# A change to a kernel

A Trainium2 kernel in raw Bass. Each change is traced through the code before it is run; then its result is given, and at the end why.

## The inputs

From the reference program:

~~~python
kernel_name = 'mk_seq_postln_d1_jaxref_r4_0fdc2e'
_drawn_inputs = setup_inputs
def setup_inputs(seed: int=0):
    np.random.seed(seed)
    _w = jnp.asarray
    def _L0_attn_setup():
        import jax, jax.numpy as jnp
        import numpy as np
        LN_EPS = 1e-05
        def _phi(x):
            return jax.nn.elu(x) + 1.0
        key = jax.random.key(seed)
        ks = jax.random.split(key, 5)
        B, N, D = (4, 2048, 256)
        s = 1.0 / np.sqrt(D)
        return {'H': jax.random.normal(ks[0], (B, N, D), dtype=jnp.float32), 'W_qkv': jax.random.normal(ks[1], (3 * D, D), dtype=jnp.float32) * s, 'b_qkv': jax.random.normal(ks[2], (3 * D,), dtype=jnp.float32) * 0.01, 'W_proj': jax.random.normal(ks[3], (D, D), dtype=jnp.float32) * s, 'b_proj': jax.random.normal(ks[4], (D,), dtype=jnp.float32) * 0.01, 'gamma': jnp.ones((D,), dtype=jnp.float32), 'beta': jnp.zeros((D,), dtype=jnp.float32)}
    _L0_attn_in = _L0_attn_setup()
    def _L0_ffn_setup():
        import jax, jax.numpy as jnp
        import numpy as np
        B, S, H = (4, 512, 256)
        E = 8
        GS = 2
        NG = E // GS
        F = int(H * 4 * (2.0 / 3.0))
        key = jax.random.key(seed)
        ks = jax.random.split(key, 7)
        sc_h = 1.0 / np.sqrt(H)
        sc_f = 1.0 / np.sqrt(F)
        return {'x': jax.random.normal(ks[0], (B, S, H), dtype=jnp.float32), 'Wr': jax.random.normal(ks[1], (H, E), dtype=jnp.float32) * sc_h, 'br': jnp.zeros((E,), dtype=jnp.float32), 'W_up': jax.random.normal(ks[2], (NG, H, F), dtype=jnp.float32) * sc_h, 'b_up': jax.random.normal(ks[3], (NG, F), dtype=jnp.float32) * 0.01, 'W_down': jax.random.normal(ks[4], (E, F, H), dtype=jnp.float32) * sc_f, 'b_down': jax.random.normal(ks[5], (E, H), dtype=jnp.float32) * 0.01}
    _L0_ffn_in = _L0_ffn_setup()
    _d = {'L0_attn_H': _L0_attn_in['H'], 'L0_attn_W_qkv': _L0_attn_in['W_qkv'], 'L0_attn_b_qkv': _L0_attn_in['b_qkv'], 'L0_attn_W_proj': _L0_attn_in['W_proj'], 'L0_attn_b_proj': _L0_attn_in['b_proj'], 'L0_attn_gamma': _L0_attn_in['gamma'], 'L0_attn_beta': _L0_attn_in['beta'], 'L0_ffn_Wr': _L0_ffn_in['Wr'], 'L0_ffn_br': _L0_ffn_in['br'], 'L0_ffn_W_up': _L0_ffn_in['W_up'], 'L0_ffn_b_up': _L0_ffn_in['b_up'], 'L0_ffn_W_down': _L0_ffn_in['W_down'], 'L0_ffn_b_down': _L0_ffn_in['b_down']}
    _x0 = _d['L0_attn_H']
    _d['L0_attn_H'] = jax.random.normal(jax.random.fold_in(jax.random.key(seed), 1), (1, 4096, 256), dtype=_x0.dtype)
    del _x0
    return _d
def setup_inputs(seed=0):
    import zlib
    import numpy as np
    out = dict(_drawn_inputs(seed))
    spreads = {'L0_attn_gamma': (1.0, 0.2), 'L0_attn_beta': (0.0, 0.1), 'L0_ffn_br': (0.0, 0.1)}
    factors = {'L0_ffn_b_up': 25.214, 'L0_ffn_b_down': 8.0}
    for name, (base, spread) in spreads.items():
        noise = np.random.default_rng([zlib.crc32(name.encode()), seed]).standard_normal(out[name].shape)
        drawn = base * np.exp(spread * noise) if base else spread * noise
        out[name] = jnp.asarray(drawn.astype(out[name].dtype))
    for name, factor in factors.items():
        out[name] = (out[name] * factor).astype(out[name].dtype)
    return out
~~~

## The kernel

This version passes the check below. Parts that the changes do not touch are left out, as marked.

~~~python
from contextlib import ExitStack
import numpy as np
import concourse.bass as bass
from concourse import mybir
P = 128
ALU = mybir.AluOpType
ACT = mybir.ActivationFunctionType
AX = mybir.AxisListType
F32 = mybir.dt.float32
BF16 = mybir.dt.bfloat16
I32 = mybir.dt.int32
N = 4096
D = 256
C = D // P
HEADS = 16
HD = D // HEADS
HH = HEADS // C
TB = 4
BLK = TB * P
NT = N // P
NB = NT // TB
E = 8
GS = 2
G = E // GS
F = int(D * 4 * (2.0 / 3.0))
FT = -(-F // P)
FR = F - (FT - 1) * P
KSEL = N // E
KT = KSEL // P
EPS = 1e-5
ROW = D + E
HC = D + 2
CH = 2 * P
NCH = N // CH
BITS = 30
RB = 2
ROUNDS = BITS // RB
CAND = (1 << RB) - 1
C_ID, C_HEAD, C_SAME, C_BEFORE, C_IOTA = (P * i for i in range(5))
C_HEAD8 = 5 * P
C_FOUR = C_HEAD8 + HH
C_TILE = C_FOUR + KT
C_PART = C_TILE + NT
C_HALF = C_PART + 1
C_EPS = C_HALF + TB
C_NEG = C_EPS + TB
C_PICK = C_NEG + TB
C_ALL = C_PICK + P
R_BK, R_BP, R_GAMMA, R_BETA = (D * i for i in range(4))
R_BR = 4 * D
R_ALL = R_BR + E
PER = N // 2 // P
PARTS = 3
HALF = PER // TB
def constants():
# ... lines 56 to 71 left out
    return c, np.tile(np.array(steps, np.int32), (P, 1))
def build(nc, x, xt, xtq, wqkv, bq, bv, wp, rows, wr, wup, bup, wdn, cst, steps, out):
    with ExitStack() as ctx:
        def sb(name, shape, dt=F32):
            return ctx.enter_context(nc.sbuf_tensor(name, shape, dt))
        def sem(name):
            return ctx.enter_context(nc.semaphore(name))
        table = nc.dram_tensor("table", [N, ROW], F32, kind="Internal").ap()
        ysum = nc.dram_tensor("ysum", [N, D], F32, kind="Internal").ap()
        ps = ctx.enter_context(nc.psum_tensor("ps", [P, 8, 512], F32))
        cs = sb("cs", [P, C_ALL])
# ... lines 83 to 89 left out
        bup_s = sb("bup_s", [P, G, FT])
        h_all = sb("h_all", [P, NT, HC])
        ht_all = sb("ht_all", [P, C, N])
        heads = sb("heads", [P, NT, D])
        early = heads[:].rearrange("p t d -> p (t d)")
# ... lines 95 to 145 left out
        mid = dead[:, 0:FT * KSEL].rearrange("p (f k) -> p f k", f=FT)
# ... lines 147 to 149 left out
        idp = sb("idp", [P, 2 * KT])
        idx = sb("idx", [P, 2, KT], I32)
        idx_add = sb("idx_add", [P, KT], I32)
        gate = sb("gate", [P, 2, KT])
        wup_s = sb("wup_s", [P, C, F])
        wdn_s = sb("wdn_s", [P, FT, D])
        xg = sb("xg", [P, KT, ROW])
        xgt = sb("xgt", [P, C, KSEL])
        yb = sb("yb", [P, KT, D])
        fst = sb("fst", [P, 2, 6])
        fmv = sb("fmv", [P, 2, TB, 2])
        fve = sb("fve", [P, 2, TB])
        frs = sb("frs", [P, 2, TB])
        fnm = sb("fnm", [P, 2, TB])
        s_stood = sem("s_stood")
        s_keyw = sem("s_keyw")
        s_wts = sem("s_wts")
        s_ring = [sem(f"s_ring{i}") for i in range(2)]
        s_h = [sem(f"s_h{i}") for i in range(2)]
        s_ht = sem("s_ht")
        s_x2b = sem("s_x2b")
        s_ones = sem("s_ones")
        s_kmm = sem("s_kmm")
# ... lines 173 to 234 left out
        s_xt = sem("s_xt")
        s_umm = sem("s_umm")
        s_mid = sem("s_mid")
        s_midone = sem("s_midone")
        s_dmm = sem("s_dmm")
        s_y = sem("s_y")
        s_idadd = sem("s_idadd")
        s_add = sem("s_add")
        s_ybfree = sem("s_ybfree")
        s_yin = [sem(f"s_yin{i}") for i in range(2)]
        s_fst = sem("s_fst")
        s_fmv = sem("s_fmv")
        s_fve = sem("s_fve")
        s_frs = sem("s_frs")
        s_fnm = sem("s_fnm")
        s_fin = sem("s_fin")
        s_out = [sem(f"s_out{i}") for i in range(2)]
        ident = cs[:, C_ID:C_ID + P]
        table_t = table.rearrange("(s p) c -> p s c", p=P)
        ysum_t = ysum.rearrange("(s p) c -> p s c", p=P)
        out_t = out.rearrange("(s p) c -> p s c", p=P)
        x_t = x.rearrange("(s p) c -> p s c", p=P)
        xt_t = xt.rearrange("(c p) n -> p c n", p=P)
        xtq_t = xtq.rearrange("(c p) n -> p c n", p=P)
        block = ctx.enter_context(nc.Block())
        def pair_steps(eng, step):
            for j in range(4):
                step(0, j, "first")
            with eng.Fori(1, NB // 2 - 1) as i:
                for j in range(4):
                    step(i, j, "loop")
            for j in range(4):
                step(NB // 2 - 1, j, "last")
            for j in range(2):
                step(NB // 2, j, "drain")
# ... lines 270 to 280 left out
        def attends(kind):
            return kind in ("attend", "begin", "second", "both", "attended")
        def prefetches(kind):
            return kind in ("attend", "begin", "second", "both")
        def has_row(kind, t, lag):
            return {"attend": False, "begin": t >= lag, "second": TB + t >= lag,
                    "drain": t < lag, "end": TB + t < lag}.get(kind, True)
        def stand(eng, semaphore, value):
            eng.wait_ge(semaphore, value)
            eng.sem_inc(s_stood, 1)
        def has(kind, t, lag):
            return {"first": t >= lag, "drain": t < lag}.get(kind, True)
        @block.sync
        def _(sp):
            sp.dma_start(wqkv_s[:, :, D:2 * D], wqkv.rearrange("(c p) e -> p c e", p=P)[:, :, D:2 * D]).then_inc(s_keyw, 16)
            sp.dma_start(rw[:], rows).then_inc(s_keyw, 16)
            def load_block(i, half):
                b = 2 * i + half
                cols = bass.ds(b * BLK, BLK)
                sp.dma_start(ht_ring[:, half], xt_t[:, :, cols]).then_inc(s_ring[half], 16)
                sp.dma_start(h_all[:, bass.ds(b * TB, TB), 0:D], x_t[:, bass.ds(b * TB, TB), :]).then_inc(s_h[half], 16)
# ... lines 302 to 313 left out
            def load_queries(b):
                cols = bass.ds(b * BLK, BLK)
                sp.dma_start(ht_all[:, :, cols], xtq_t[:, :, cols]).then_inc(s_ht, 16)
# ... lines 317 to 322 left out
            with sp.Fori(1, NB) as b:
                stand(sp, s_ht, 16 * b)
                load_queries(b)
            def load_up(g):
                sp.dma_start(wup_s[:], wup[bass.ds(g, 1)].rearrange("g (c p) f -> p (g c) f", p=P)).then_inc(s_wup, 16)
            def load_down(e):
                full = (FT - 1) * P
                sp.dma_start(wdn_s[:, 0:FT - 1, :],
                             wdn[bass.ds(e, 1), 0:full, :].rearrange("g (f p) d -> p (g f) d", p=P)).then_inc(s_wdn, 16)
                sp.dma_start(wdn_s[0:FR + 1, FT - 1:FT, :],
                             wdn[bass.ds(e, 1), full:F + 1, :].rearrange("g p d -> p g d")).then_inc(s_wdn, 16)
            load_up(0)
            load_down(0)
            def store(m, u):
                stand(sp, s_x1, TB * m + (u + 1 + TB))
                tile = TB * m + u
                sp.dma_start(table_t[:, bass.ds(tile, 1), 0:D], x1[:, u:u + 1, :]).then_inc(s_x1out[u], 16)
                sp.dma_start(ysum_t[:, bass.ds(tile, 1), :], x1[:, u:u + 1, :]).then_inc(s_x1out[u], 16)
            def regroup(row, t):
                sp.dma_start(att[:, t % TB:t % TB + 1, :], heads[:, bass.ds(row, 1), :]).then_inc(s_attin[t % TB], 16)
            def move(n, t, kind):
                row = TB * (n - HALF) + t
# ... lines 345 to 350 left out
                if has_row(kind, t, 0) and not (kind == "last" and t > 0):
                    if kind == "attended" and t == TB - 3:
                        sp.wait_ge(s_att, NT + 2)
                    if kind != "begin" or t > 0:
                        stand(sp, s_turnmm, row)
                    regroup(row + 3, t + 3)
            for t in range(TB):
                sp.sem_inc(s_x1out[t], 32)
            tile_steps(sp, move)
            sp.wait_ge(s_prob, 1)
            with nc.allow_non_contiguous_dma(reason="eight probabilities a token"):
                sp.dma_start(table_t[:, :, D:ROW], prob[:]).then_inc(s_probout, 16)
            for e in range(1, GS):
                sp.wait_ge(s_dmm, KT * e)
                load_down(e)
            with sp.Fori(1, G) as g:
                stand(sp, s_umm, GS * FT * g)
                load_up(g)
                for k in range(GS):
                    stand(sp, s_dmm, GS * KT * g + KT * k)
                    load_down(GS * g + k)
            sp.wait_ge(s_ybfree, E + 1)
            with sp.Fori(0, NB // 2) as i:
                for half in range(2):
                    tiles = bass.ds((2 * i + half) * TB, TB)
                    sp.dma_start(h_all[:, tiles, 0:D], ysum_t[:, tiles, :]).then_inc(s_yin[half], 16)
                    stand(sp, s_yin[half], 16 * i + 16)
            with sp.Fori(0, NB // 2) as i:
                for half in range(2):
                    b = 2 * i + half
                    tiles = bass.ds(b * TB, TB)
                    stand(sp, s_fin, TB * b + 3 * TB)
                    sp.dma_start(out_t[:, tiles, :], h_all[:, tiles, 0:D]).then_inc(s_out[half], 16)
                    stand(sp, s_out[half], 16 * i + 16)
        @block.tensor
        def _(pe):
            def keys(i, j, kind):
                bank = j % 2
                if has(kind, j, 0):
                    if j % 2 == 0:
                        pe.wait_ge(s_ring[j // 2], 16 * i + 16)
                    pe.wait_ge(s_kx, 4 * i + (j + 1))
                    for u in range(2):
                        for c in range(C):
                            at = (2 * (j % 2) + u) * P
                            mm = pe.matmul(ps[:, bank, u * D:(u + 1) * D], ht_ring[:, j // 2, c, at:at + P],
                                           wqkv_s[:, c, D:2 * D], start=(c == 0), stop=(c == C - 1))
                    mm.then_inc(s_kmm, 1)
                if has(kind, j, 2):
                    back = j - 2
                    pe.wait_ge(s_key, 4 * i + (back + 1))
                    if j % 2 == 0:
                        if j == 0:
                            pe.wait_ge(s_h[1], 16 * i)
                        else:
                            pe.wait_ge(s_h[0], 16 * i + 16)
                    for u in range(2):
                        for c in range(C):
                            begins = kind == "first" and back == 0 and u == 0
                            ends_ = kind == "drain" and j == 1 and u == 1
                            mm = pe.matmul(ps[:, 2 + c, 0:HC], key[:, back % 4, u, c * P:(c + 1) * P],
                                           h_all[:, bass.ds(i * 8 + (2 * back + u), 1), :].rearrange("p a h -> p (a h)"),
                                           start=begins, stop=ends_, skip_group_check=True)
                    mm.then_inc(s_khmm, 1)
            def queries(n, m):
                for c in range(C):
                    mm = pe.matmul(ps[:, m, :], wqkv_s[:, c, m * P:(m + 1) * P], ht_all[:, c, bass.ds(n * BLK, BLK)],
                                   start=(c == 0), stop=(c == C - 1))
                mm.then_inc(s_qmm, 1)
# ... lines 420 to 442 left out
            def tokens(n, t, kind):
                row = TB * (n - HALF) + t
                turns = 0
                if has_row(kind, t, 0) or has_row(kind, t, 5):
                    pe.wait_ge(s_turned, row + 1)
                if has_row(kind, t, 0):
                    pe.wait_ge(s_attin[t], 16 * (n - HALF) + 16)
                    for c in range(C):
                        mm = pe.transpose(ps[:, 4, c * P:(c + 1) * P], att[:, t, c * P:(c + 1) * P], ident)
                    turns = 1
                if has_row(kind, t, 5):
                    pe.wait_ge(s_x1, row - 4 + TB)
                    for c in range(C):
                        mm = pe.transpose(ps[:, 4, D + c * P:D + (c + 1) * P], x1[:, (t - 5) % TB, c * P:(c + 1) * P], ident)
                    turns = 1
                if turns:
                    mm.then_inc(s_turnmm, 1)
                if has_row(kind, t, 6):
                    pe.wait_ge(s_turned, row + 1)
                    for c in range(C):
                        mm = pe.matmul(ps[:, 7, bass.ds((row - 6) * E, E)], turned[:, (t - 1) % TB, C + c, :], wr_s[:, c, :],
                                       start=(c == 0), stop=(c == C - 1))
                    mm.then_inc(s_lmm, 1)
                if has_row(kind, t, 1):
                    pe.wait_ge(s_turned, row + 1)
                    pe.wait_ge(s_zg, row)
                    bank = ps[:, 5 + (t - 1) % 2, 0:D]
                    pe.matmul(bank, pick_parts[:], bp_parts[:], start=True, stop=False)
                    for c in range(C):
                        mm = pe.matmul(bank, turned[:, (t - 1) % TB, c, :], wp_s[:, c, :], start=False, stop=(c == C - 1))
                    mm.then_inc(s_zmm, 1)
                if attends(kind):
                    if t % 2 == 0:
                        pe.wait_ge(s_q, 2 * n + (t // 2 + 1))
                    pe.wait_ge(s_att, TB * n + (t + 1))
                    for c in range(C):
                        mm = pe.matmul(ps[:, 2 + t % 2, c * (P + HH):(c + 1) * (P + HH)], qt[:, c, t * P:(t + 1) * P],
                                       kvk[:, c, :], start=True, stop=True)
                    mm.then_inc(s_amm, 1)
                if prefetches(kind) and t < C:
                    pe.wait_ge(s_qread, C * n + (t + 1))
                    if t == 0:
                        pe.wait_ge(s_ht, 16 * n + 32)
                    queries(n + 1, t)
# ... lines 487 to 505 left out
            def lists(e):
                pe.wait_ge(s_hot, e + 1)
                for s in range(NT):
                    mm = pe.matmul(ps[:, 6, 0:2 * KT], hot[:, s, :], pay[:, s].rearrange("p w k -> p (w k)"),
                                   start=(s == 0), stop=(s == NT - 1))
                mm.then_inc(s_idmm, 1)
            def turn(e):
                pe.wait_ge(s_gat, 16 * KT * e + 16 * KT)
                for c in range(C):
                    for k in range(KT):
                        mm = pe.transpose(ps[:, 2 + c, k * P:(k + 1) * P], xg[:, k, c * P:(c + 1) * P], ident)
                mm.then_inc(s_xtmm, 1)
            def expert(g, k, last):
                e = GS * g + k
                if not last:
                    lists(e + 1)
                pe.wait_ge(s_xt, C * e + C)
                if k == 0:
                    pe.wait_ge(s_wup, 16 * g + 16)
                for f in range(FT):
                    width = P if f < FT - 1 else FR
                    pe.wait_ge(s_mid, e * FT + (f + 1))
                    for c in range(C):
                        mm = pe.matmul(ps[0:width, f % 2, :], wup_s[:, c, f * P:f * P + width], xgt[:, c, :],
                                       start=(c == 0), stop=(c == C - 1))
                    mm.then_inc(s_umm, 1)
                if not last:
                    turn(e + 1)
                pe.wait_ge(s_wdn, 32 * e + 32)
                for j in range(KT):
                    pe.wait_ge(s_y, e * KT + (j + 1))
                    for f in range(FT):
                        rows_ = P if f < FT - 1 else FR + 1
                        if j == 0:
                            pe.wait_ge(s_mid, e * FT + (f + 3))
                        mm = pe.matmul(ps[:, 4 + j % 2, 0:D], mid[0:rows_, f, j * P:(j + 1) * P], wdn_s[0:rows_, f, :],
                                       start=(f == 0), stop=(f == FT - 1))
                    mm.then_inc(s_dmm, 1)
# ... lines 544 to 552 left out
        def _(dve):
            dve.memset(h_all[:, :, D:HC], 1.0).then_inc(s_ones, 1)
            dve.sem_inc(s_kx, 2)
            def keys(i, j, kind):
                if has(kind, j, 0):
                    dve.wait_ge(s_kmm, 4 * i + (j + 1))
                    if kind != "first" or j >= 2:
                        dve.wait_ge(s_key, 4 * i + (j - 1))
                    dve.tensor_tensor(kx[:, j % 2, :].rearrange("p (u d) -> p u d", u=2),
                                      ps[:, j % 2, :].rearrange("p (u d) -> p u d", u=2),
                                      rw[:, R_BK:R_BK + D].unsqueeze(1).to_broadcast([P, 2, D]), ALU.add).then_inc(s_kx, 1)
                if has(kind, j, 1):
                    dve.wait_ge(s_kexp, 4 * i + j)
                    b = (j - 1) % 2
                    dve.scalar_tensor_tensor(out=key[:, (j - 1) % 4].rearrange("p u d -> p (u d)"), in0=kx[:, b, :], scalar=0.0,
                                             in1=kexp[:, b, :], op0=ALU.max, op1=ALU.add).then_inc(s_key, 1)
                if kind in ("loop", "last"):
                    double(4 * i + (j - 4))
            def double(pair):
                dve.wait_ge(s_khmm, pair + 1)
                tiles = h_all[:, bass.ds(2 * pair, 2), 0:D]
                dve.scalar_tensor_tensor(out=tiles, in0=tiles, scalar=2.0,
                                         in1=rw[:, R_BETA:R_BETA + D].unsqueeze(1).to_broadcast([P, 2, D]),
                                         op0=ALU.mult, op1=ALU.add).then_inc(s_x2b, 1)
# ... lines 577 to 606 left out
            def make_q(n, half):
                cols = slice(half * BLK // 2, (half + 1) * BLK // 2)
                if half == 0:
                    dve.wait_ge(s_qread, C * n + C)
                dve.scalar_tensor_tensor(out=qt[:, :, cols], in0=qexp[:, :, cols], scalar=1.0, in1=qrel[:, :, cols],
                                         op0=ALU.min, op1=ALU.add).then_inc(s_q, 1)
            def tokens(n, t, kind):
                tile = TB * (n - HALF) + t
                if has_row(kind, t, 3):
                    u = (t - 3) % TB
                    dve.wait_ge(s_rs, tile - 2)
                    dve.wait_ge(s_zg, tile)
                    dve.wait_ge(s_x1, tile - 2)
                    dve.scalar_tensor_tensor(out=us[:, u, :], in0=zg[:, u, :], scalar=rstd[:, u:u + 1],
                                             in1=h_all[:, bass.ds(tile - 3, 1), 0:D].rearrange("p a d -> p (a d)"),
                                             op0=ALU.mult, op1=ALU.add).then_inc(s_us, 1)
                    dve.wait_ge(s_us, tile - 2)
                    dve.bn_stats(st[:, 1, :], us[:, u, :]).then_inc(s_st2, 1)
                if attends(kind):
                    dve.wait_ge(s_amm, TB * n + (t + 1))
                    bank = ps[:, 2 + t % 2, 0:C * (P + HH)].rearrange("p (c w) -> p c w", c=C)
                    dve.tensor_scalar(den[:, t].rearrange("p (c h) -> p c h", c=C), bank[:, :, P:P + HH], 1e-6, None,
                                      ALU.max).then_inc(s_den, 1)
                    dve.wait_ge(s_den, 2 * TB * n + (2 * t + 1))
                    dve.reciprocal(rden[:, t, :], den[:, t, :]).then_inc(s_den, 1)
                if has_row(kind, t, 3):
                    stand(dve, s_st2, tile - 2)
                    dve.bn_aggr(mv2[:, (t - 3) % TB, :], st[:, 1, :]).then_inc(s_mv2, 1)
                if attends(kind):
                    w = 0 if kind == "attend" else 1
                    j = bass.ds(TB * (n - HALF * w) + t, 1)
                    dve.wait_ge(s_den, 2 * TB * n + (2 * t + 2))
                    dve.tensor_tensor(heads[:, PER * w:PER * (w + 1), :].rearrange("p (c h) (j d) -> p c h j d", c=C, j=PER)[:, :, :, j, :].rearrange("p c h j d -> p c h (j d)"),
                                      bank[:, :, 0:P].rearrange("p c (h d) -> p c h d", h=HH),
                                      rden[:, t, :].rearrange("p (c h) -> p c h", c=C).unsqueeze(3).to_broadcast([P, C, HH, HD]),
                                      ALU.mult).then_inc(s_att, 1)
                if prefetches(kind) and t >= TB // 2:
                    make_q(n + 1, t - TB // 2)
                if has_row(kind, t, 1):
                    u = (t - 1) % TB
                    bank = ps[:, 5 + u % 2, 0:D]
                    dve.wait_ge(s_zmm, tile)
                    dve.bn_stats(st[:, 0, :], bank).then_inc(s_st, 1)
                    stand(dve, s_st, tile)
                    dve.bn_aggr(mv[:, u, :], st[:, 0, :]).then_inc(s_mv, 1)
                    dve.wait_ge(s_mv, tile)
                    dve.scalar_tensor_tensor(out=zg[:, u, :], in0=bank, scalar=mv[:, u, 0:1], in1=rw[:, R_GAMMA:R_GAMMA + D],
                                             op0=ALU.subtract, op1=ALU.mult).then_inc(s_zg, 1)
# ... lines 655 to 702 left out
            dve.wait_ge(s_pick, 4)
            dve.tensor_tensor(junk[:, 1, :], junk[:, 0, :], equal[:], ALU.mult).then_inc(s_pick, 1)
            dve.wait_ge(s_pick, 5)
            dve.tensor_tensor(chosen[:], junk[:, 1, :], above[:], ALU.add).then_inc(s_pick, 1)
            dve.wait_ge(s_pick, 6)
            dve.tensor_tensor_scan(place[:], chosen[:], chosen[:], 0.0, ALU.add, ALU.max).then_inc(s_sel, 1)
            dve.wait_ge(s_tot, ROUNDS + 2)
            dve.tensor_copy(ends[:, 3:4], ps[:, 1, 0:1]).then_inc(s_pick, 1)
            dve.wait_ge(s_pick, 7)
            dve.scalar_tensor_tensor(out=scan[:], in0=place[:], scalar=ends[:, 3:4], in1=chosen[:],
                                     op0=ALU.add, op1=ALU.mult).then_inc(s_pick, 1)
            dve.wait_ge(s_pickmm, 1)
            dve.tensor_scalar(slot_i[:], ps[:, 0, 0:CH], -1.0, None, ALU.add).then_inc(s_slot, 1)
            dve.wait_ge(s_slot, 1)
            dve.tensor_scalar(part_i[:], slot_i[:], KT.bit_length() - 1, None, ALU.arith_shift_right).then_inc(s_slot, 1)
            dve.tensor_scalar(four_i[:], slot_i[:], KT - 1, None, ALU.bitwise_and).then_inc(s_slot, 1)
            dve.wait_ge(s_slot, 3)
            dve.tensor_copy(part_f[:], part_i[:]).then_inc(s_slot, 1)
            dve.tensor_copy(four_f[:], four_i[:]).then_inc(s_slot, 1)
            dve.wait_ge(s_slot, 5)
            def spread(e):
                shape = [P, NT, KT]
                part = part_f[:].rearrange("p (s e) -> p s e", e=E)[:, :, bass.ds(e, 1)]
                four = four_f[:].rearrange("p (s e) -> p s e", e=E)[:, :, bass.ds(e, 1)]
                dve.tensor_tensor(eq4[:], four.to_broadcast(shape),
                                  cs[:, C_FOUR:C_FOUR + KT].unsqueeze(1).to_broadcast(shape), ALU.is_equal).then_inc(s_eq4, 1)
                dve.wait_ge(s_eq4, e + 1)
                dve.tensor_tensor(pay[:, :, 0, :], eq4[:], cs[:, C_TILE:C_TILE + NT].unsqueeze(2).to_broadcast(shape), ALU.mult)
                dve.tensor_scalar(pay[:, :, 1, :], eq4[:], cs[:, C_PART:C_PART + 1], None, ALU.mult)
                dve.tensor_tensor(hot, part.to_broadcast([P, NT, P]),
                                  cs[:, C_IOTA:C_IOTA + P].unsqueeze(1).to_broadcast([P, NT, P]), ALU.is_equal).then_inc(s_hot, 1)
            def numbers(e, k):
                dve.wait_ge(s_idmm, e + 1)
                dve.tensor_copy(idp[:], ps[:, 6, 0:2 * KT]).then_inc(s_idp, 1)
                dve.wait_ge(s_idp, e + 1)
                dve.scalar_tensor_tensor(out=idx[:, k, :], in0=idp[:, 0:KT], scalar=float(P), in1=idp[:, KT:2 * KT],
                                         op0=ALU.mult, op1=ALU.add).then_inc(s_idx, 1)
            def gates(e, k):
                dve.wait_ge(s_gat, 16 * KT * e + 16 * KT)
                dve.tensor_copy(gate[:, k, :].unsqueeze(2), xg[:, :, bass.ds(D + e, 1)]).then_inc(s_gate, 1)
            def expert(g, k, last):
                e = GS * g + k
                if not last:
                    numbers(e + 1, 1 - k)
                    if last is False:
                        spread(e + 2)
                    gates(e + 1, 1 - k)
                dve.wait_ge(s_ybfree, e + 1)
                dve.tensor_copy(idx_add[:], idx[:, k, :]).then_inc(s_idadd, 1)
                for j in range(KT):
                    dve.wait_ge(s_dmm, KT * e + (j + 1))
                    dve.tensor_scalar(yb[:, j, :], ps[:, 4 + j % 2, 0:D], gate[:, k, j:j + 1], None, ALU.mult).then_inc(s_y, 1)
            dve.sem_inc(s_y, 2)
            spread(0)
            numbers(0, 0)
            spread(1)
            gates(0, 0)
            with dve.Fori(0, G - 1) as g:
                for k in range(GS):
                    expert(g, k, False)
            expert(G - 1, 0, 0)
            expert(G - 1, 1, True)
            def last_norm(i, half):
                b = 2 * i + half
                dve.wait_ge(s_yin[half], 16 * i + 16)
                dve.wait_ge(s_fnm, 2 * b + 2)
                for t in range(TB):
                    dve.bn_stats(fst[:, t % 2, :], h_all[:, bass.ds(b * TB + t, 1), 0:D].rearrange("p a d -> p (a d)")).then_inc(s_fst, 1)
                    stand(dve, s_fst, TB * b + (t + 1))
                    dve.bn_aggr(fmv[:, half, t, :], fst[:, t % 2, :]).then_inc(s_fmv, 1)
            with dve.Fori(0, NB // 2) as i:
                for half in range(2):
                    last_norm(i, half)
        @block.scalar
        def _(act):
            def keys(i, j, kind):
                if not has(kind, j, 0):
                    return
                act.wait_ge(s_kx, 4 * i + (j + 3))
                if kind != "first" or j >= 2:
                    act.wait_ge(s_key, 4 * i + (j - 1))
                act.activation(kneg[:, j % 2, :], kx[:, j % 2, :], ACT.Relu, scale=-1.0).then_inc(s_kneg, 1)
                act.wait_ge(s_kneg, 4 * i + (j + 1))
                act.activation(kexp[:, j % 2, :], kneg[:, j % 2, :], ACT.Exp, scale=-1.0).then_inc(s_kexp, 1)
            pair_steps(act, keys)
            def queries(n, m):
                act.wait_ge(s_qmm, C * n + (m + 1))
                act.activation(qrel[:, m, :], ps[:, m, :], ACT.Relu, bias=bq_s[:, m:m + 1])
                act.activation(qexp[:, m, :], ps[:, m, :], ACT.Exp, bias=bq_s[:, m:m + 1]).then_inc(s_qread, 1)
            def tokens(n, t, kind):
                tile = TB * (n - HALF) + t
                first = 0 if has_row(kind, t, 0) else C
                last = 2 * C if has_row(kind, t, 5) else C
                if first < last:
                    act.wait_ge(s_turnmm, tile + 1)
                    act.copy(turned[:, t, first:last, :].rearrange("p c k -> p (c k)"), ps[:, 4, first * P:last * P]).then_inc(s_turned, 1)
                if prefetches(kind) and t < C:
                    act.wait_ge(s_q, 2 * n + 2)
                    queries(n + 1, t)
                if has_row(kind, t, 3):
                    u = (t - 3) % TB
                    act.wait_ge(s_shift2, tile - 2)
                    act.wait_ge(s_x1out[u], 32 * (n - HALF) + (32 if t == 3 else 0))
                    act.activation(x1[:, u, :], us[:, u, :], ACT.Identity, bias=shift2[:, u:u + 1],
                                   scale=rstd2[:, u:u + 1]).then_inc(s_x1, 1)
            act.sem_inc(s_turned, 1)
            act.sem_inc(s_x1, TB)
            act.wait_ge(s_wts, 16 * 9)
            for m in range(C):
                queries(0, m)
            tile_steps(act, tokens)
            act.wait_ge(s_soft, 2)
            act.activation(lg[:], prob[:], ACT.Exp).then_inc(s_exp, 1)
            def turn(e):
                act.wait_ge(s_xtmm, e + 1)
                for c in range(C):
                    act.copy(xgt[:, c, :], ps[:, 2 + c, :]).then_inc(s_xt, 1)
            def expert(g, k, last):
                e = GS * g + k
                for f in range(FT):
                    width = P if f < FT - 1 else FR
                    stand(act, s_umm, FT * e + (f + 1))
                    act.activation(mid[0:width, f, :], ps[0:width, f % 2, :], ACT.Silu,
                                   bias=bup_s[0:width, bass.ds(g, 1), f:f + 1].rearrange("p a f -> p (a f)")).then_inc(s_mid, 1)
                if not last:
                    turn(e + 1)
            act.sem_inc(s_mid, 2)
            turn(0)
            with act.Fori(0, G - 1) as g:
                for k in range(GS):
                    expert(g, k, False)
            expert(G - 1, 0, False)
            expert(G - 1, 1, True)
            def last_norm(i, half):
                b = 2 * i + half
                stand(act, s_fnm, 2 * b + 6)
                for t in range(TB):
                    row = h_all[:, bass.ds(b * TB + t, 1), 0:D].rearrange("p a d -> p (a d)")
                    act.activation(row, row, ACT.Identity, bias=fnm[:, half, t:t + 1], scale=frs[:, half, t:t + 1]).then_inc(s_fin, 1)
            act.sem_inc(s_fin, 2 * TB)
            with act.Fori(0, NB // 2) as i:
                for half in range(2):
                    last_norm(i, half)
        @block.gpsimd
        def _(pool):
            def tokens(n, t, kind):
                tile = TB * (n - HALF) + t
                if has_row(kind, t, 3):
                    u = (t - 3) % TB
                    pool.wait_ge(s_mv2, tile - 2)
                    pool.tensor_tensor(ve2[:, u:u + 1], mv2[:, u, 1:2], cs[:, C_EPS:C_EPS + 1], ALU.add).then_inc(s_ve2, 1)
                    pool.tensor_tensor(nm[:, u:u + 1], mv2[:, u, 0:1], cs[:, C_NEG:C_NEG + 1], ALU.mult).then_inc(s_nm, 1)
                    pool.wait_ge(s_ve2, tile - 2)
                    pool.tensor_tensor(rstd2[:, u:u + 1], ve2[:, u:u + 1], cs[:, C_HALF:C_HALF + 1], ALU.pow).then_inc(s_rs2, 1)
                    pool.wait_ge(s_nm, tile - 2)
                    pool.wait_ge(s_rs2, tile - 2)
                    pool.tensor_tensor(shift2[:, u:u + 1], nm[:, u:u + 1], rstd2[:, u:u + 1], ALU.mult).then_inc(s_shift2, 1)
                if has_row(kind, t, 1):
                    u = (t - 1) % TB
                    pool.wait_ge(s_mv, tile)
                    pool.tensor_tensor(ve[:, u:u + 1], mv[:, u, 1:2], cs[:, C_EPS:C_EPS + 1], ALU.add).then_inc(s_ve, 1)
                    pool.wait_ge(s_ve, tile)
                    pool.tensor_tensor(rstd[:, u:u + 1], ve[:, u:u + 1], cs[:, C_HALF:C_HALF + 1], ALU.pow).then_inc(s_rs, 1)
            pool.wait_ge(s_wts, 16 * 9)
            tile_steps(pool, tokens)
            for t in range(TB):
                pool.wait_ge(s_x1out[t], 32 * NB + 32)
            pool.wait_ge(s_probout, 16)
            def gather(e, k, slot_used):
                if slot_used:
                    pool.wait_ge(s_xtmm, e)
                    pool.wait_ge(s_gate, e)
                stand(pool, s_idx, e + 1)
                for j in range(KT):
                    pool.indirect_dma_start(out=xg[:, j, :], out_offset=None, in_=table[:, :],
                                            in_offset=bass.IndirectOffsetOnAxis(ap=idx[:, k, j:j + 1], axis=0)).then_inc(s_gat, 16)
            def add_rows(e):
                pool.wait_ge(s_y, KT * e + (KT + 2))
                stand(pool, s_idadd, e + 1)
                for j in range(KT):
                    pool.indirect_dma_start(out=ysum[:, :], out_offset=bass.IndirectOffsetOnAxis(ap=idx_add[:, j:j + 1], axis=0),
                                            in_=yb[:, j, :], in_offset=None, compute_op=ALU.add).then_inc(s_add, 16)
                pool.wait_ge(s_add, 16 * KT * e + 16 * KT)
                pool.sem_inc(s_ybfree, 1)
            pool.sem_inc(s_ybfree, 1)
            gather(0, 0, False)
            with pool.Fori(0, G - 1) as g:
                for k in range(GS):
                    gather(GS * g + (k + 1), 1 - k, True)
                    add_rows(GS * g + k)
            gather(E - 1, 1, True)
            add_rows(E - 2)
            add_rows(E - 1)
            def last_norm(i, half):
                b = 2 * i + half
                pool.wait_ge(s_fmv, TB * b + TB)
                pool.wait_ge(s_fin, TB * b + TB)
                pool.tensor_tensor(fve[:, half, :], fmv[:, half, :, 1], cs[:, C_EPS:C_EPS + TB], ALU.add).then_inc(s_fve, 1)
                pool.wait_ge(s_fve, b + 1)
                pool.tensor_tensor(frs[:, half, :], fve[:, half, :], cs[:, C_HALF:C_HALF + TB], ALU.pow).then_inc(s_frs, 1)
                pool.wait_ge(s_frs, b + 1)
                pool.tensor_tensor(fnm[:, half, :], fmv[:, half, :, 0], frs[:, half, :], ALU.mult).then_inc(s_fnm, 1)
                pool.wait_ge(s_fnm, 2 * b + 5)
                pool.tensor_tensor(fnm[:, half, :], fnm[:, half, :], cs[:, C_NEG:C_NEG + TB], ALU.mult).then_inc(s_fnm, 1)
            pool.sem_inc(s_fnm, 4)
            with pool.Fori(0, NB // 2) as i:
                for half in range(2):
                    last_norm(i, half)
def kernel(L0_attn_H, L0_attn_W_qkv, L0_attn_b_qkv, L0_attn_W_proj, L0_attn_b_proj, L0_attn_gamma, L0_attn_beta,
           L0_ffn_Wr, L0_ffn_br, L0_ffn_W_up, L0_ffn_b_up, L0_ffn_W_down, L0_ffn_b_down):
    import concourse.bacc as bacc
    from concourse.bass_utils import run_bass_kernel_spmd
    x = np.asarray(L0_attn_H)[0]
    bqkv = np.asarray(L0_attn_b_qkv)
    rows = np.concatenate([bqkv[D:2 * D], L0_attn_b_proj, L0_attn_gamma, L0_attn_beta, L0_ffn_br])
    bup = np.zeros((G, FT * P), np.float32)
    bup[:, :F] = L0_ffn_b_up
    cst, steps = constants()
    xs = x.reshape(PER, 2, P, D).transpose(1, 0, 2, 3).reshape(N, D)
    xq = x.reshape(2, P, PER, D).transpose(0, 2, 1, 3).reshape(N, D)
    ins = {
        "x": xs,
        "xt": xs.T,
        "xtq": xq.T,
        "wqkv": np.asarray(L0_attn_W_qkv).T,
        "bq": bqkv[:D].reshape(C, P).T,
        "bv": bqkv[2 * D:].reshape(1, D),
        "wp": np.asarray(L0_attn_W_proj).T,
        "rows": np.broadcast_to(rows, (P, R_ALL)),
        "wr": np.asarray(L0_ffn_Wr),
        "wup": np.asarray(L0_ffn_W_up),
        "bup": bup.reshape(G, FT, P).transpose(2, 0, 1),
        "wdn": np.concatenate([L0_ffn_W_down, np.asarray(L0_ffn_b_down)[:, None, :]], axis=1),
        "cst": cst,
        "steps": steps,
    }
    nc = bacc.Bacc("TRN2", target_bir_lowering=False, num_devices=1)
    arrays, args = {}, []
    for name, a in ins.items():
        a = np.ascontiguousarray(a)
        arrays[name] = a
        args.append(nc.dram_tensor(name, a.shape, mybir.dt.from_np(a.dtype), kind="ExternalInput").ap())
    args.append(nc.dram_tensor("out", (N, D), F32, kind="ExternalOutput").ap())
    build(nc, *args)
    r = run_bass_kernel_spmd(nc, [arrays], core_ids=[0])
    return r.results[0]["out"].reshape(2, PER, P, D).transpose(1, 0, 2, 3).reshape(1, N, D)
~~~

## The check

Each version is built for the chip and then run in the instruction-level simulator with its race detector on. The run must end, and the outputs must be finite and agree with the reference within bounds. A version can fail by a data race, a semaphore race, a deadlock, NaN or inf, wrong values, a read of memory that it has not written, or a refusal by the build. The simulator fills memory that was never written with NaN and refuses most reads of bytes that still belong to an earlier tile. The race detector takes semaphore waits and drains, with what follows from them, as order. Queue order serves between TensorE's matmuls and transposes, except in the row-tile case below; on another engine it does not order a compute instruction's write after an earlier compute instruction's read, whatever the distance. It also counts as data races, when nothing orders them, two engines on one PSUM bank and 32-partition quadrant, reads included; two matmuls from different row tiles of one tiling mode into one bank and quadrant; and two Pool instructions in which different Q7 cores both read or both write the same 16 partitions, the cores being counted from each operand's start partition. A wait on an engine's compute instruction covers its earlier compute instructions. Most reads of SBUF or PSUM bytes last written under another tensor's name are refused, padding included.

## Change 1, to the kernel above

~~~diff
--- before.py
+++ after.py
@@ -35,6 +35,8 @@
 BITS = 30
 RB = 2
 ROUNDS = BITS // RB
+LATE = E - GS
+NORMS = NT + GS * KT
 CAND = (1 << RB) - 1
 C_ID, C_HEAD, C_SAME, C_BEFORE, C_IOTA = (P * i for i in range(5))
 C_HEAD8 = 5 * P
@@ -156,11 +158,12 @@
         xg = sb("xg", [P, KT, ROW])
         xgt = sb("xgt", [P, C, KSEL])
         yb = sb("yb", [P, KT, D])
-        fst = sb("fst", [P, 2, 6])
-        fmv = sb("fmv", [P, 2, TB, 2])
-        fve = sb("fve", [P, 2, TB])
-        frs = sb("frs", [P, 2, TB])
-        fnm = sb("fnm", [P, 2, TB])
+        y_late = early[:, 0:KT * D].rearrange("p (j d) -> p j d", j=KT)
+        o_late = early[:, KT * D:3 * KT * D].rearrange("p (k j d) -> p k j d", k=GS, j=KT)
+        stats = early[:, 3 * KT * D:4 * KT * D]
+        fst = stats[:, 0:TB * 6].rearrange("p (t s) -> p t s", t=TB)
+        fmv = stats[:, 32:32 + 2 * NORMS].rearrange("p (t s) -> p t s", s=2)
+        fve, frs, fmr, fnm = (stats[:, at:at + NORMS] for at in range(32 + 2 * NORMS, 32 + 6 * NORMS, NORMS))
         s_stood = sem("s_stood")
         s_keyw = sem("s_keyw")
         s_wts = sem("s_wts")
@@ -241,14 +244,18 @@
         s_idadd = sem("s_idadd")
         s_add = sem("s_add")
         s_ybfree = sem("s_ybfree")
-        s_yin = [sem(f"s_yin{i}") for i in range(2)]
+        s_yin = [sem(f"s_yin{i}") for i in range(NB)]
+        s_ylate = sem("s_ylate")
+        s_into = sem("s_into")
         s_fst = sem("s_fst")
         s_fmv = sem("s_fmv")
         s_fve = sem("s_fve")
         s_frs = sem("s_frs")
+        s_fmr = sem("s_fmr")
         s_fnm = sem("s_fnm")
         s_fin = sem("s_fin")
-        s_out = [sem(f"s_out{i}") for i in range(2)]
+        s_out = sem("s_out")
+        s_late = sem("s_late")
         ident = cs[:, C_ID:C_ID + P]
         table_t = table.rearrange("(s p) c -> p s c", p=P)
         ysum_t = ysum.rearrange("(s p) c -> p s c", p=P)
@@ -363,25 +370,31 @@
             for e in range(1, GS):
                 sp.wait_ge(s_dmm, KT * e)
                 load_down(e)
-            with sp.Fori(1, G) as g:
+            with sp.Fori(1, G - 1) as g:
                 stand(sp, s_umm, GS * FT * g)
                 load_up(g)
                 for k in range(GS):
                     stand(sp, s_dmm, GS * KT * g + KT * k)
                     load_down(GS * g + k)
-            sp.wait_ge(s_ybfree, E + 1)
-            with sp.Fori(0, NB // 2) as i:
-                for half in range(2):
-                    tiles = bass.ds((2 * i + half) * TB, TB)
-                    sp.dma_start(h_all[:, tiles, 0:D], ysum_t[:, tiles, :]).then_inc(s_yin[half], 16)
-                    stand(sp, s_yin[half], 16 * i + 16)
-            with sp.Fori(0, NB // 2) as i:
-                for half in range(2):
-                    b = 2 * i + half
-                    tiles = bass.ds(b * TB, TB)
-                    stand(sp, s_fin, TB * b + 3 * TB)
-                    sp.dma_start(out_t[:, tiles, :], h_all[:, tiles, 0:D]).then_inc(s_out[half], 16)
-                    stand(sp, s_out[half], 16 * i + 16)
+            sp.wait_ge(s_umm, FT * LATE)
+            load_up(G - 1)
+            sp.wait_ge(s_dmm, KT * LATE)
+            load_down(LATE)
+            sp.wait_ge(s_ybfree, LATE + 1)
+            for b in range(NB):
+                tiles = slice(b * TB, (b + 1) * TB)
+                sp.dma_start(h_all[:, tiles, 0:D], ysum_t[:, tiles, :]).then_inc(s_yin[b], 16)
+            def store_block(b):
+                sp.wait_ge(s_fin, TB * (b + 1))
+                tiles = slice(b * TB, (b + 1) * TB)
+                sp.dma_start(out_t[:, tiles, :], h_all[:, tiles, 0:D]).then_inc(s_out, 16)
+            for b in range(2):
+                store_block(b)
+            sp.wait_ge(s_dmm, KT * (E - 1))
+            load_down(E - 1)
+            for b in range(2, NB):
+                store_block(b)
+            sp.wait_ge(s_late, 16 * GS * KT)
         @block.tensor
         def _(pe):
             def keys(i, j, kind):
@@ -740,13 +753,11 @@
             def gates(e, k):
                 dve.wait_ge(s_gat, 16 * KT * e + 16 * KT)
                 dve.tensor_copy(gate[:, k, :].unsqueeze(2), xg[:, :, bass.ds(D + e, 1)]).then_inc(s_gate, 1)
-            def expert(g, k, last):
+            def expert(g, k):
                 e = GS * g + k
-                if not last:
-                    numbers(e + 1, 1 - k)
-                    if last is False:
-                        spread(e + 2)
-                    gates(e + 1, 1 - k)
+                numbers(e + 1, 1 - k)
+                spread(e + 2)
+                gates(e + 1, 1 - k)
                 dve.wait_ge(s_ybfree, e + 1)
                 dve.tensor_copy(idx_add[:], idx[:, k, :]).then_inc(s_idadd, 1)
                 for j in range(KT):
@@ -759,20 +770,39 @@
             gates(0, 0)
             with dve.Fori(0, G - 1) as g:
                 for k in range(GS):
-                    expert(g, k, False)
-            expert(G - 1, 0, 0)
-            expert(G - 1, 1, True)
-            def last_norm(i, half):
-                b = 2 * i + half
-                dve.wait_ge(s_yin[half], 16 * i + 16)
-                dve.wait_ge(s_fnm, 2 * b + 2)
-                for t in range(TB):
-                    dve.bn_stats(fst[:, t % 2, :], h_all[:, bass.ds(b * TB + t, 1), 0:D].rearrange("p a d -> p (a d)")).then_inc(s_fst, 1)
-                    stand(dve, s_fst, TB * b + (t + 1))
-                    dve.bn_aggr(fmv[:, half, t, :], fst[:, t % 2, :]).then_inc(s_fmv, 1)
-            with dve.Fori(0, NB // 2) as i:
-                for half in range(2):
-                    last_norm(i, half)
+                    expert(g, k)
+            def moments(done, first, row, count):
+                if done:
+                    dve.wait_ge(s_fmv, done)
+                for t in range(count):
+                    dve.bn_stats(fst[:, t, :], row(t)).then_inc(s_fst, 1)
+                for t in range(count):
+                    dve.wait_ge(s_fst, done + t + 1)
+                    dve.bn_aggr(fmv[:, first + t, :], fst[:, t, :]).then_inc(s_fmv, 1)
+            def block_moments(b, done):
+                dve.wait_ge(s_yin[b], 16)
+                moments(done, b * TB, lambda t: h_all[:, b * TB + t, 0:D], TB)
+            def late_sum(e, j):
+                dve.wait_ge(s_dmm, KT * e + (j + 1))
+                dve.scalar_tensor_tensor(out=yb[:, j, :], in0=ps[:, 4 + j % 2, 0:D], scalar=gate[:, e - LATE, j:j + 1],
+                                         in1=y_late[:, j, :], op0=ALU.mult, op1=ALU.add).then_inc(s_y, 1)
+            numbers(E - 1, 1)
+            gates(E - 1, 1)
+            dve.wait_ge(s_ybfree, LATE + 1)
+            dve.wait_ge(s_ylate, 16 * KT)
+            for j in range(KT):
+                late_sum(LATE, j)
+                block_moments(j, j * TB)
+            dve.wait_ge(s_y, KT * (LATE + 1) + 2)
+            moments(KT * TB, NT, lambda t: yb[:, t, :], KT)
+            for b in range(KT, NB):
+                block_moments(b, b * TB + KT)
+            dve.wait_ge(s_ylate, 2 * 16 * KT)
+            dve.wait_ge(s_fin, NT + KT)
+            for j in range(KT):
+                late_sum(E - 1, j)
+                dve.wait_ge(s_y, KT * (E - 1) + j + 3)
+                moments(NT + KT + j, NT + KT + j, lambda t: yb[:, j, :], 1)
         @block.scalar
         def _(act):
             def keys(i, j, kind):
@@ -817,13 +847,15 @@
                 act.wait_ge(s_xtmm, e + 1)
                 for c in range(C):
                     act.copy(xgt[:, c, :], ps[:, 2 + c, :]).then_inc(s_xt, 1)
+            def up(g, e, f):
+                width = P if f < FT - 1 else FR
+                stand(act, s_umm, FT * e + (f + 1))
+                act.activation(mid[0:width, f, :], ps[0:width, f % 2, :], ACT.Silu,
+                               bias=bup_s[0:width, bass.ds(g, 1), f:f + 1].rearrange("p a f -> p (a f)")).then_inc(s_mid, 1)
             def expert(g, k, last):
                 e = GS * g + k
                 for f in range(FT):
-                    width = P if f < FT - 1 else FR
-                    stand(act, s_umm, FT * e + (f + 1))
-                    act.activation(mid[0:width, f, :], ps[0:width, f % 2, :], ACT.Silu,
-                                   bias=bup_s[0:width, bass.ds(g, 1), f:f + 1].rearrange("p a f -> p (a f)")).then_inc(s_mid, 1)
+                    up(g, e, f)
                 if not last:
                     turn(e + 1)
             act.sem_inc(s_mid, 2)
@@ -831,18 +863,26 @@
             with act.Fori(0, G - 1) as g:
                 for k in range(GS):
                     expert(g, k, False)
+            def normed(done, tile, out_, in_):
+                act.wait_ge(s_fnm, done + 1)
+                act.activation(out_, in_, ACT.Identity, bias=fnm[:, tile:tile + 1], scale=frs[:, tile:tile + 1]).then_inc(s_fin, 1)
+            def normed_row(tile):
+                row = h_all[:, tile, 0:D]
+                normed(tile + (KT if tile >= NT // 2 else 0), tile, row, row)
             expert(G - 1, 0, False)
-            expert(G - 1, 1, True)
-            def last_norm(i, half):
-                b = 2 * i + half
-                stand(act, s_fnm, 2 * b + 6)
-                for t in range(TB):
-                    row = h_all[:, bass.ds(b * TB + t, 1), 0:D].rearrange("p a d -> p (a d)")
-                    act.activation(row, row, ACT.Identity, bias=fnm[:, half, t:t + 1], scale=frs[:, half, t:t + 1]).then_inc(s_fin, 1)
-            act.sem_inc(s_fin, 2 * TB)
-            with act.Fori(0, NB // 2) as i:
-                for half in range(2):
-                    last_norm(i, half)
+            for tile in range(3 * TB):
+                normed_row(tile)
+            between = [lambda tile=tile: normed_row(tile) for tile in range(3 * TB, 4 * TB)]
+            between += [lambda j=j: normed(NT // 2 + j, NT + j, o_late[:, 0, j, :], yb[:, j, :]) for j in range(KT)]
+            between += [lambda tile=tile: normed_row(tile) for tile in range(4 * TB, 5 * TB)]
+            for f in range(FT):
+                up(G - 1, E - 1, f)
+                for norm in between[2 * f:2 * f + 2]:
+                    norm()
+            for tile in range(5 * TB, NT):
+                normed_row(tile)
+            for j in range(KT):
+                normed(NT + KT + j, NT + KT + j, o_late[:, 1, j, :], yb[:, j, :])
         @block.gpsimd
         def _(pool):
             def tokens(n, t, kind):
@@ -890,24 +930,48 @@
                 for k in range(GS):
                     gather(GS * g + (k + 1), 1 - k, True)
                     add_rows(GS * g + k)
+            def factors(done, first, count):
+                at = slice(first, first + count)
+                pool.wait_ge(s_fmv, done + count)
+                pool.tensor_tensor(fve[:, at], fmv[:, at, 1], cs[:, C_EPS:C_EPS + count], ALU.add).then_inc(s_fve, count)
+                pool.wait_ge(s_fve, done + count)
+                pool.tensor_tensor(frs[:, at], fve[:, at], cs[:, C_HALF:C_HALF + count], ALU.pow).then_inc(s_frs, count)
+                pool.wait_ge(s_frs, done + count)
+                pool.tensor_tensor(fmr[:, at], fmv[:, at, 0], frs[:, at], ALU.mult).then_inc(s_fmr, count)
+                pool.wait_ge(s_fmr, done + count)
+                pool.tensor_tensor(fnm[:, at], fmr[:, at], cs[:, C_NEG:C_NEG + count], ALU.mult).then_inc(s_fnm, count)
+            def late_rows(k):
+                for j in range(KT):
+                    pool.indirect_dma_start(out=y_late[:, j, :], out_offset=None, in_=ysum[:, :],
+                                            in_offset=bass.IndirectOffsetOnAxis(ap=idx[:, k, j:j + 1], axis=0)).then_inc(s_ylate, 16)
+            pool.wait_ge(s_ybfree, LATE + 1)
+            late_rows(0)
             gather(E - 1, 1, True)
-            add_rows(E - 2)
-            add_rows(E - 1)
-            def last_norm(i, half):
-                b = 2 * i + half
-                pool.wait_ge(s_fmv, TB * b + TB)
-                pool.wait_ge(s_fin, TB * b + TB)
-                pool.tensor_tensor(fve[:, half, :], fmv[:, half, :, 1], cs[:, C_EPS:C_EPS + TB], ALU.add).then_inc(s_fve, 1)
-                pool.wait_ge(s_fve, b + 1)
-                pool.tensor_tensor(frs[:, half, :], fve[:, half, :], cs[:, C_HALF:C_HALF + TB], ALU.pow).then_inc(s_frs, 1)
-                pool.wait_ge(s_frs, b + 1)
-                pool.tensor_tensor(fnm[:, half, :], fmv[:, half, :, 0], frs[:, half, :], ALU.mult).then_inc(s_fnm, 1)
-                pool.wait_ge(s_fnm, 2 * b + 5)
-                pool.tensor_tensor(fnm[:, half, :], fnm[:, half, :], cs[:, C_NEG:C_NEG + TB], ALU.mult).then_inc(s_fnm, 1)
-            pool.sem_inc(s_fnm, 4)
-            with pool.Fori(0, NB // 2) as i:
-                for half in range(2):
-                    last_norm(i, half)
+            for b in range(KT):
+                factors(b * TB, b * TB, TB)
+            for b in range(NB):
+                pool.wait_ge(s_yin[b], 16)
+            pool.wait_ge(s_y, KT * (LATE + 1) + 2)
+            for j in range(KT):
+                pool.indirect_dma_start(out=ysum[:, :], out_offset=bass.IndirectOffsetOnAxis(ap=idx[:, 0, j:j + 1], axis=0),
+                                        in_=yb[:, j, :], in_offset=None).then_inc(s_into, 16)
+            factors(KT * TB, NT, KT)
+            factors(KT * TB + KT, KT * TB, TB)
+            pool.wait_ge(s_into, 16 * KT)
+            late_rows(1)
+            for b in range(KT + 1, NB):
+                factors(b * TB + KT, b * TB, TB)
+            def late_out(k, j):
+                pool.wait_ge(s_fin, NT + KT * k + j + 1)
+                pool.indirect_dma_start(out=out[:, :], out_offset=bass.IndirectOffsetOnAxis(ap=idx[:, k, j:j + 1], axis=0),
+                                        in_=o_late[:, k, j, :], in_offset=None).then_inc(s_late, 16)
+            pool.wait_ge(s_out, 16 * NB)
+            for j in range(KT):
+                late_out(0, j)
+            pool.wait_ge(s_late, 16 * KT)
+            for j in range(KT):
+                factors(NT + KT + j, NT + KT + j, 1)
+                late_out(1, j)
 def kernel(L0_attn_H, L0_attn_W_qkv, L0_attn_b_qkv, L0_attn_W_proj, L0_attn_b_proj, L0_attn_gamma, L0_attn_beta,
            L0_ffn_Wr, L0_ffn_br, L0_ffn_W_up, L0_ffn_b_up, L0_ffn_W_down, L0_ffn_b_down):
     import concourse.bacc as bacc
~~~

### Trace

1. The diff in order.
 - Constants: `LATE = E - GS` = 6; `NORMS = NT + GS*KT` = 32 + 8 = 40 (KSEL = 512, KT = 4).
 - SBUF: `fst`, `fmv`, `fve`, `frs`, `fnm` become views of `early` (tensor `heads`), with `y_late`, `o_late`, `fmr` beside them.
 - Semaphores: `s_yin` has 8 entries; `s_ylate`, `s_into`, `s_fmr`, `s_late` are new; `s_out` is single.
 - sync: last group's weights unrolled, block loads after `LATE + 1`, stores, the late down load.
 - vector: `expert` loses its `last`; moments and `late_sum` follow.
 - scalar: `up`, and norms interleaved with the last expert.
 - gpsimd: factors, late gathers of `ysum`, a scatter into it, scatters into `out`.

2. Space of the views. `heads` is [128, 32, 256], so `early` has 8192 columns. `y_late` is 0:1024, `o_late` 1024:3072, `stats` 3072:4096. Inside `stats`, `fst` is 0:24, `fmv` 32:112, then four runs of 40 from 112 to 272, within 1024. `range(112, 272, 40)` yields four starts. Columns 4096 on are untouched. Does anything else use `early` during the experts? The name exists already; its users are in omitted lines 95 to 145, before the experts or not. `hot`, `eq4`, `pay`, `mid` are defined there, and `mid` comes from `dead`, whose parent is not printed. The printed lines do not settle whether `hot` lies in `early`. `hot` may lie in the upper half of `early`; the placement of the views in 0:4096 is compatible with that.

3. Values of `s_ybfree`. Initial inc 1, then one per `add_rows`. The loop does experts 0..5, giving 7 = LATE + 1. Waits of 7 in sync, vector and gpsimd are met. `add_rows(e)` waits `s_add` 64e+64, so all six experts' sums stand in `ysum`.

4. Weights. sync's loop covers g = 1, 2; then `s_umm` 66 (FT: F = 682, FT = 6, so 36), that is FT*LATE = 36, equal to GS*FT*3. Then `load_down(6)` after `s_dmm` 24 and `load_down(7)` after `s_dmm` 28. TensorE waits `s_wdn` 32e+32: 224 and 256. Order of loads is kept. The first value named, 66, is wrong; 36 is the right one.

5. Deadlock trace. sync: after `load_down(6)`, waits `s_ybfree` 7, loads 8 blocks, then `store_block(0)`, `(1)` wait `s_fin` 4 and 8, and only then `load_down(7)`. Scalar runs `expert(G-1,0,False)`: six `up`, then `turn(7)` needing `s_xtmm` 8. TensorE's expert 6: `lists(7)` needs `s_hot` 8 from `spread(7)`, made in vector's `expert(5)` as `spread(e+2)`. It then waits `s_xt`, runs up, `turn(7)` waiting `s_gat` for gather 7. gpsimd's gather(7) waits `s_xtmm` 7, `s_gate` 7 (gates 6 done in expert 5) and `s_idx` 8 from `numbers(7)`. Vector issues `numbers(E-1,1)` first; `s_idmm` 8 comes from `lists(7)`. No cycle.

6. Vector then: `gates(7,1)`, waits, `late_sum(6,0)` waits `s_dmm` 25; TensorE's down for j = 0, 1 needs `s_y` 24+1 and 24+2. `s_y` starts 2, plus 24 after six experts, so 26 is there; j = 2 needs 27, given by `late_sum(6,0)`. `block_moments(0,0)` waits `s_yin[0]`: met. `moments` waits `done` only if nonzero: `s_fmv` 4, own earlier increments. Good. After four blocks `s_fmv` = 16 and `s_fst` = 16. `moments(16, 32, yb, 4)` gives 20; blocks 4..7 with done 20, 24, 28, 32; final 36. Late: done = 36 + j. Matches `factors(done = NT+KT+j)`. Factors order: blocks 0-3 done 0..12; late 0 done 16; block 4 done 20, then blocks 5..7 done 24..32. Consistent.

7. Scalar waits on `s_fnm`: `normed_row(tile)` waits tile+1 for tile < 16 and tile+5 beyond; factors inc by count 4 per block, so tile 0 is met at 4. Late row j waits 17+j, met at 20. Tile 16 waits 21, met at 24. Late 1: 37+j. `s_fin` count order: tiles 0..15 give 16, four late give 20, tiles 16..31 give 36, last 40. `store_block(b)` waits 4(b+1): b = 3 at 16 is exact; b = 4 waits 20, which is met after tiles 0..15 plus the four late rows, before tile 16 is normalised.

8. Does anything hold block 4's store later? `sp.wait_ge(s_fin, TB * (b + 1))` with b = 4 gives 20. The sequence in `between`: 12..15, late 0..3, 16..19. So at 20 no tile of block 4 is normed. Block 4 (tiles 16..19) would need 24. Is `late_out` needed in a different count? `late_out(0,j)` waits `NT + j + 1` = 33+, so it does not compensate. Block 7 waits 32, while its tiles 28..31 finish at 36. Does an earlier sync wait cover it? Between b = 1 and b = 2 there is `s_dmm` 28, about expert 6. No `s_fin` wait of 36 exists in sync; `s_late` comes after. Hence the store of block b ≥ 4 reads `h_all` while scalar writes `row` in place: read and write unordered, and rows of raw sums reach `out`.

9. Does a later write overwrite those rows? Late scatters cover only rows of experts 6 and 7. Other rows of blocks 4 to 7 keep whatever the store read. With `s_fin` at 20 the next ACTIVATE on tile 16 has been queued right behind; the DMA read of four tiles overlaps it. The detector sees no order between the store's read and the activation's write.

10. Remaining places. `late_rows(0)` reads `ysum` after all adds; `yb` is free by `s_ybfree`. `late_rows(1)` rewrites `y_late` after `s_into`; vector's earlier reads of `y_late` are covered by gpsimd's wait `s_y` 30. The wait `s_fin` 36 before `late_sum(7)` protects `yb` from scalar's reads, and the scatter's reads of `yb` are covered through `s_ylate` 128 following `s_into`. `s_y` 28+j+3 for the late rows: 30 before, 31 after j = 0, correct. TensorE's down for expert 7, j = 0 needs `s_y` 29: met at 30. The last scatters wait `s_out` 128, and `late_out(1)` follows `s_late` 64, so repeated tokens land in order.

11. PSUM: bank 4+j%2 read by vector after `s_dmm`, rewritten by TensorE after `s_y`; ordered. `idx[:,0]` is no longer rewritten after `numbers(6,0)`, so the scatters' offsets stand.

12. Weighing. The certain fault is `store_block` for b = 4..7: its count leaves out the KT late norms that scalar places after tile 15. The overlap is found on every schedule as unordered accesses to `h_all`; wrong values would follow, but the race detector should speak first. The forecast is a data race.

Verdict before the run: it fails with a data race (chance of passing: 4 in 100).

### Result

The version failed with a data race.

~~~text
RaceCondition: Single-core race (core 0)
READ(h_all) without proper synchronization with prior op WRITE(h_all) which is Activation instruction #218, but this READ is only synchronized with Activation instructions through #216. The current op is SDMA packets on HWDGE queue of SP (qSPDynamicHW) engines 0,1,2,3,4,5,6,7,8,9,10,11,12,13,14,15 (#164 on engine 0).
Prior Instruction I-3505 : ACT Activation wait:S[s_fnm]>=21 out=[dt.float32@h_all_set+4128:[[8256, 128], [1, 256]]] in=[dt.float32@h_all_set+4128:[[8256, 128], [1, 256]], dt.float32@heads_set+3320:[[8192, 128], [1, 1]], dt.float32@heads_set+3240:[[8192, 128], [1, 1]], 0] func=ActivationFunctionType.Identity  update:S[s_fin]++1
Current Instruction I-497 :  SP DMACopy wait:S[s_fin]>=20 out=[dt.float32@out_set+524288:[[256, 128], [32768, 4], [1, 256]]] in=[dt.float32@h_all_set+4128:[[8256, 128], [258, 4], [1, 256]]] queue=qSPDynamicHW mode=Copy oob_is_err=True cce_op=AluOpType.bypass single_packet=False ant_dge_precooked=True  update:S[s_out]+=16
~~~

## Trying a fix

Step 8 found it. Activation #218 (`s_fnm>=21`) norms tile 16, whose columns start at 4128 = 16 * 258. The block 4 store waits `s_fin>=20`, reaching only Activation #216. Its wait must add `KT`, and so must blocks 5 to 7; `late_out` already counts past `NT`.

~~~diff
--- before.py
+++ after.py
@@ -386,5 +386,5 @@
                 sp.dma_start(h_all[:, tiles, 0:D], ysum_t[:, tiles, :]).then_inc(s_yin[b], 16)
             def store_block(b):
-                sp.wait_ge(s_fin, TB * (b + 1))
+                sp.wait_ge(s_fin, TB * (b + 1) + (KT if b >= NB // 2 else 0))
                 tiles = slice(b * TB, (b + 1) * TB)
                 sp.dma_start(out_t[:, tiles, :], h_all[:, tiles, 0:D]).then_inc(s_out, 16)
~~~

Blocks 4 to 7 now wait for 24, 28, 32 and 36, exactly when their last tile is normed; blocks 0 to 3 keep 4 to 16. The count of 36 is reached before expert 7's late rows, so no cycle with `s_out` or `s_dmm` arises. A second fault could still hide in the final scatters, or in an overlap of `early` with left-out views, but the printed order of those parts holds. A pass is likely. Chance of passing: 88 in 100.

The patched version passed the check.

The run confirms the counts 24 to 36; the patched version was not run on a chip. The patch cures the fault: each later store waits for its block's last norm and no more, so the change keeps its interleaving and only the premature stores are lost. Another place would be `normed`, with a separate semaphore for the late rows, but then the waits on `s_fin` in `late_out` and before `late_sum(E - 1, j)` need recounting.

## Why change 1 failed

A wait for a count orders the instructions whose increments make up that count, taken in the scalar queue's order, those ahead of them in that queue, and what follows from the waits of these; it orders none behind them in that queue. Before the change only the tile norms followed the initial `2 * TB` on `s_fin`, and the store's `TB * b + 3 * TB` counted just those through its own block.

A chip would be harmed as well: engines and DMA meet only through semaphores, so the store can send un-normalised `ysum` rows to `out`, and later scatters rewrite only the rows chosen by experts 6 and 7.

The trace in hindsight. The forecast was right. Steps 7 and 8 decided it. Step 4 is false at "then `s_umm` 66", which it corrects itself: `FT * LATE` = 36. Step 9 is false at "has been queued right behind": `up(G - 1, E - 1, 4)` stands between the last late row and tile 16. Step 10 holds: the wait for 16 × KT = 64 ends expert 6's scatters before expert 7's begin. Step 2 rested on left-out lines and guessed that `hot` may lie in the upper half of `early`. The failing run stopped at block 4, so it does not settle that doubt; the patched version passed with the same views, so the check found no clash, though that does not show where `hot` lies. Step 2 also counts `mid` among the left-out definitions, but its line is printed.

To carry over. When work on other buffers is slipped into a queue whose instructions raise a shared semaphore, recount every wait on that semaphore, on whichever engine, whose count lies past the first inserted increment.
